# A change to a kernel

A Trainium2 kernel in raw Bass. Each change is traced through the code before it is run; then its result is given, and at the end why.

## The inputs

From the reference program:

~~~python
kernel_name = 'mk_gps_d1_gnn_r8_f9cb1d'
~~~

The reference program's inputs, by name, type and shape:

~~~text
x: float32 [1250, 1024]
src: int32 [40000]
dst: int32 [40000]
L0_gnn_W: float32 [1024, 1024]
L0_gnn_b: float32 [1024]
L0_mix_Wq: float32 [1024, 1024]
L0_mix_bq: float32 [1024]
L0_mix_Wk: float32 [1024, 1024]
L0_mix_bk: float32 [1024]
L0_mix_Wv: float32 [1024, 1024]
L0_mix_bv: float32 [1024]
L0_mix_Wo: float32 [1024, 1024]
L0_mix_bo: float32 [1024]
L0_ffn_clip_x: float32 [1]
L0_ffn_clip_down: float32 [1]
L0_ffn_w_gate: float32 [352, 1024]
L0_ffn_w_up: float32 [352, 1024]
L0_ffn_w_down: float32 [1024, 352]
~~~

## The kernel

This version passes the check below. Parts that the changes do not touch are left out, as marked.

~~~python
from contextlib import ExitStack
import concourse.bass as bass
from concourse import mybir
ALU = mybir.AluOpType
ACT = mybir.ActivationFunctionType
AX = mybir.AxisListType
F32 = mybir.dt.float32
F16 = mybir.dt.float16
BF16 = mybir.dt.bfloat16
I32 = mybir.dt.int32
U32 = mybir.dt.uint32
U16 = mybir.dt.uint16
I8 = mybir.dt.int8
P = 128
HALF = 512
N, D = 1250, 1024
T = -(-N // P)
LAST = N - (T - 1) * P
NP = T * P
K = D // P
# ... lines 21 to 23 left out
EC = 125
# ... lines 25 to 28 left out
G = 3
KV_GROUPS, LATE_GROUPS, Q_GROUPS = 4, 5, (16, 12)
GROUPS = T * KV_GROUPS + (T - 2) * LATE_GROUPS + sum(Q_GROUPS)
CP = GROUPS * G
FF = 352
FB = -(-FF // P)
FR = [min(P, FF - P * b) for b in range(FB)]
# ... lines 36 to 40 left out
NCH = [(0, 256), (256, 512), (768, 256), (1024, N - 1024)]
# ... lines 42 to 47 left out
def gps_layer(nc, x, src, dst, gnn_W, gnn_b, Wq, bq, Wk, bk, Wv, bv, Wo, bo,
              clip_x, clip_down, w_gate, w_up, w_down, out):
    with ExitStack() as ctx:
        def sb(name, shape, dt):
            return ctx.enter_context(nc.sbuf_tensor(name, shape, dt))
        def sems(*names):
            return {n: ctx.enter_context(nc.semaphore(n)) for n in names}
        bank = [ctx.enter_context(nc.psum_tensor(f"bank{i}", [P, HALF], F32)) for i in range(8)]
        proj, kv_acc, tp, agg = bank[0:2], bank[2:4], bank[4:6], bank[6:8]
        m_bank = tp + proj
        SLOT = K * HALF
        EXTRA = 8 * SLOT + 11 * D
        mem = sb("mem", [P, EXTRA + 2 * P + 1024 + 2 * D // 4 + FB * NP // 4], F32)
        def part(at, *dims, dt=F32):
            size = 1
            for d in dims:
                size *= d
            words = size * {F16: 2, BF16: 2, I8: 1}.get(dt, 4) // 4
            a = mem[:, at:at + words]
            if dt != F32:
                a = a.bitcast(dt)
            if len(dims) == 2:
                a = a.rearrange("p (a b) -> p a b", b=dims[1])
            if len(dims) == 3:
                a = a.rearrange("p (a b c) -> p a b c", b=dims[1], c=dims[2])
            return a
# ... lines 74 to 77 left out
        RAW = XIN + 2 * D
        w_raw = [part(0 if i == 1 else RAW, K, HALF) for i in range(8)]
        QT = RAW + SLOT
        qT = part(QT, T, 2 * K, P, dt=F16)
        k_t, v_t = [[part(QT + (2 * j + i) * HALF, HALF) for i in range(2)] for j in range(2)]
        bk_b, bv_b = [part(QT + 2 * D + i * D, D) for i in range(2)]
        e_src, e_dst = [part(QT + 4 * D + 3 * EC * i, 3, EC) for i in range(2)]
        e_tmp = part(QT + 4 * D + 6 * EC, 3, EC)
        bq_rows = part(QT + 6 * D, P)[0:K]
        XT = QT + T * D
# ... lines 88 to 100 left out
        at = 2 * D
# ... lines 102 to 104 left out
        at += FB * D // 2
        d_row = part(at, D)
        at += D
        ones_m = part(at, P)
        diag = part(at + P, 4, P)
        assert at + 5 * P <= 2 * SLOT
        C0 = XT
        H0 = 2 * SLOT
# ... lines 113 to 120 stand in the diff
        assert FB * NP * 3 // 2 + 4 * D <= T * D
        max_diag = part(EXTRA, 2, P)
        at = EXTRA + 2 * P
        q8 = [part(at + i * D // 4, D, dt=I8) for i in range(4)]
        at += D
        raw8 = [part(at + i * D // 4, D, dt=I8) for i in range(2)]
        at += 2 * D // 4
        h8 = part(at, FB, NP, dt=I8)
        counts = sb("counts", [P, NP * T], U16)
        keyT = sb("keyT", [P, CP + 2 * G], F32)
        loT = sb("loT", [P, CP + 2 * G], F32)
        base_row = sb("base_row", [1, CP], I32)
        iota_w = sb("iota_w", [P, G, WC], BF16)
        iota_p = sb("iota_p", [P, P], BF16)
        hot_dst_mem = sb("hot_dst", [P, D], BF16)
# ... lines 136 to 142 stand in the diff
        cols = sb("cols", [P, 256], F32)
        col_at = [0]
        def col(n=1):
# ... lines 146 to 151 left out
        mx, m_col, ones, s_d, rs_d, max_inv = col(T), col(), col(), col(), col(), col()
# ... lines 153 to 155 left out
        bq_c = sb("bq_c", [P, K], F32)
        clip = sb("clip", [P, 8], F32)
        flags = sb("flags", [1, 2], I32)
        ones_r = sb("ones_r", [1, P], F32)
# ... lines 160 to 166 stand in the diff
                  "m_hi", "m_lo", "max_col", "max_T")
        SB = sems("xb_in0", "xb_in1", "x_bias", "a_ready", "mix_full", "agg_full", "mix_moved", "agg_moved",
                  "b_var", "b_rstd", "b_max", "a_more", "a_more_used")
        SF = sems("raw_in0", "raw_in1", "wq_ready", "w16_ready", "wT_full", "wT_moved", "diag", "drow_full")
        SC = sems("clip_in", "c_step", "m_prev", "m_ready", "m_all", "exp", "silu_table", "h_max", "h_rs", "h_8", "hq_first", "d_row", "gus", "xn_columns", "affine", "q_ready", "qT_full",
# ... lines 172 to 189 left out
        def kv_halves(h, t, groups):
            half = 0 if isinstance(t, int) and (h, t) == (0, 2) else len(groups) // 2
            return groups[:half], groups[half:]
        def kv_groups(h, t, par):
            n, first = KV_GROUPS, (T * h + t - 2) * KV_GROUPS
            if h == 1 and not isinstance(t, int):
                n, first = LATE_GROUPS, T * KV_GROUPS + (t - 2) * LATE_GROUPS
            return [(first + i, (n * par + i) % 2) for i in range(n)]
        def q_groups(c, q, j):
            n = Q_GROUPS[c] // 8
            extra = Q_GROUPS[c] % 8 // 4
            first = T * KV_GROUPS + (T - 2) * LATE_GROUPS + sum(Q_GROUPS[:c]) + q * (Q_GROUPS[c] // 2)
            at = j * n + j // 2 * extra
            return [(first + at + i, (at + i) % 2) for i in range(n + extra * (j % 2))]
# ... lines 204 to 206 left out
        moves_of = [1 if kind == "gu" else 2 for kind, _, _ in pieces]
        UNIT = [(c, b) for c in range(len(NCH)) for b in range(FB)]
        HQ_PARTS = [(0, P), (P, P), (2 * P, 2 * P), (4 * P, 3 * P), (7 * P, 3 * P)]
        WEIGHTS_AFTER = {(1, K - 1): ((6, 0), (6, 1)), (2, 1): ((7, 0),), (2, 2): ((7, 1),)}
# ... lines 211 to 219 stand in the diff
        block = ctx.enter_context(nc.Block())
        @block.sync
        def _(sp):
# ... lines 223 to 251 stand in the diff
            load_w(2)
            load_x(3)
            for t in range(4, T):
                load_x(t, LAST if t == T - 1 else P)
            load_w(3)
            load_w(4)
            for i in (5, 6, 7):
                load_w(i)
            def load_wo(n):
                sp.dma_start(wo[n], Wo.rearrange("(k p) n -> p k n", p=P)[:, :, n * HALF:(n + 1) * HALF]).then_inc(SM[f"wo_in{n}"], 16)
            sp.wait_ge(SM["deg_full"], 1)
            sp.wait_ge(SM["max_col"], 1)
            load_wo(0)
            sp.wait_ge(S["g_full"], T)
            load_wo(1)
            sp.wait_ge(SM["prod_full"], PAIRS)
            sp.dma_start(gb_b, gnn_b.rearrange("(a n) -> a n", a=1).broadcast_to([P, D])).then_inc(SM["gb_in"], 16)
            sp.dma_start(x_t[0], x[0:P, :]).then_inc(SB["xb_in0"], 16)
            sp.dma_start(x_t[1], x[P:2 * P, :]).then_inc(SB["xb_in1"], 16)
            sp.wait_ge(SM["prod_full"], 2 * PAIRS)
            sp.dma_start(bo_b, bo.rearrange("(a n) -> a n", a=1).broadcast_to([P, D])).then_inc(SM["bo_in"], 16)
            def load_piece(i):
                kind, a, b = pieces[i]
                if i < 2:
                    sp.wait_ge(SM["prod_full"], 2 * PAIRS)
                else:
                    sp.wait_ge(SF["wq_ready"], i - 1)
                if kind == "gu":
                    sp.dma_start(raw[i % 2][0:FR[b], :], (w_gate, w_up)[a][b * P:b * P + FR[b], :]).then_inc(SF[f"raw_in{i % 2}"], 16)
# ... lines 281 to 285 left out
            for t in range(T - 2):
                for i in {6: (8, 9), 7: ()}.get(t, (t + 2,)):
                    load_piece(i)
                sp.wait_ge(SB["b_max"], t + 1)
                rows = LAST if t == T - 3 else P
                sp.dma_start(x_t[t % 2][0:rows, :], x[P * (t + 2):P * (t + 2) + rows, :]).then_inc(SB[f"xb_in{t % 2}"], 16)
            def store_out(t, rows):
                for n in range(2):
                    sp.wait_ge(SC[f"y_ready{n}"], t + 1)
                sp.dma_start(out[bass.ds(P * t, rows), :],
                             x2[0:rows, bass.ds(t, 1), :].rearrange("p a d -> p (a d)")).then_inc(SC["stored"], 16)
            with sp.Fori(0, T - 1) as t:
                store_out(t, P)
            store_out(T - 1, LAST)
            sp.wait_ge(SC["stored"], 16 * T)
# ... lines 301 to 307 stand in the diff
            pool.iota(iota_w[:, :, :], [[0, G], [1, WC]], base=0, channel_multiplier=0,
                      allow_small_or_imprecise_dtypes=True).then_inc(S["consts"], 1)
            pool.iota(iota_p[:, :], [[1, P]], base=0, channel_multiplier=0,
                      allow_small_or_imprecise_dtypes=True).then_inc(S["consts"], 1)
# ... lines 312 to 323 stand in the diff
                pool.wait_ge(S["adj_mm"], g + 1)
                pool.wait_ge(S["consts"], 3)
                one_hot_src(g + 2, i)
            pool.wait_ge(S["columns"], 2)
            pool.wait_ge(S["consts"], 3)
            one_hot_src(0, 0)
            one_hot_src(1, 1)
# ... lines 331 to 353 left out
            for t in range(T):
                s = slice(Y_DVE[t], D)
                pool.wait_ge(SC["y_moved"], 2 * t + 2)
                pool.wait_ge(S["consts"], 3)
                pool.tensor_tensor(x2[:, t, s], x2[:, t, s], y_t[t % 4][:, s], ALU.add).then_inc(SC["y_ready1"], 1)
        @block.tensor
        def _(pe):
            def transposes(t, par):
                pe.wait_ge(S["ln_done"], t + 1)
                for j in range(2):
                    if not (isinstance(t, int) and t == 0):
                        pe.wait_ge(S["xT_lo"], 2 * t + j - 1)
                        pe.wait_ge(S["xT_hi"], 2 * t + j - 1)
                    for k in range(4):
                        last = pe.transpose(tp[j][:, k * P:(k + 1) * P],
# ... lines 369 to 375 stand in the diff
                for c in range(G):
# ... lines 377 to 383 stand in the diff
                for at, (k, a, b) in enumerate(parts):
                    if fresh_x and (a, k) in ((0, 0), (0, 4), (1, 0), (1, 4)) and b == 0:
                        pe.wait_ge(S[("xT_hi", "xT_lo")[a]], 2 * t + k // 4 + 1)
                    if fresh_w and k in (0, 4) and a == 0:
                        pe.wait_ge(S[("w_hi", "w_lo")[b]], 2 * i + k // 4 + 1)
                    last = pe.matmul(o[:, :], xT[:, a * K + k, bass.ds(t * P, P)], w16[i][:, k, b, :],
# ... lines 390 to 395 stand in the diff
                s = T * h + t
                fixed = isinstance(t, int)
                rows = LAST if fixed and t == T - 1 else P
                pe.wait_ge(S["k_relu"], s + 1)
                pe.wait_ge(S["kv_evac"], 4 if fixed and s < 2 else 2 * s + 2)
                for p in range(4):
                    last = pe.matmul(kv_acc[h][:, p * P:(p + 1) * P], v_t[par][0:rows, p * P:(p + 1) * P],
                                     k_t[par][0:rows, p * P:(p + 1) * P], start=(fixed and t == 0 and p == 0),
                                     stop=(fixed and t == T - 1), skip_group_check=True)
# ... lines 405 to 412 stand in the diff
            transposes(2, 0)
            pe.wait_ge(S["kv_evac"], 2)
            node_unit(1, 1, proj[1], S["kv_full"])
# ... lines 416 to 418 left out
            for b, (c0, n) in enumerate(EB):
                pe.transpose(agg[0][0:EC, c0:c0 + n], e_dst[0:n, b, :], ident[0:n, 0:n])
# ... lines 421 to 423 left out
            pe.wait_ge(S["bias_in"], 48)
            pe.transpose(tp[0][:, C:C + K], bq_rows, ident[0:K, 0:K]).then_inc(S["edges_T"], 1)
            def tile(h, t, par, t2):
                s = T * h + t
                fixed = isinstance(t, int)
                beside_k, beside_v = kv_halves(h, t, kv_groups(h, t, par))
                pe.wait_ge(S["kv_evac"], 2 * s - 1)
# ... lines 431 to 437 left out
                if h == 0 and not (fixed and t == T - 1):
                    if fixed and t == 2:
                        pe.wait_ge(S["columns"], 5)
                    transposes(t + 1, 1 - par)
                pe.wait_ge(S["kv_evac"], 2 * s)
                node_unit(2 * h + 1, t, proj[1], S["kv_full"], beside_v, fresh_w=(h == 1 and fixed and t == 0))
            kv_tiles(pe, tile)
            def q_blocks(c, q):
                t0, n = QCH[c]
                for j in range(4):
                    if isinstance(q, int) and (c, q, j) == (0, 0, 1):
                        pe.wait_ge(S["kv_evac"], 4 * T)
                    pe.wait_ge(S["q_lo"], K * c + 4 * q + j + 1)
                    groups = q_groups(c, q, j) if c < 2 else []
                    for k in range(K):
                        for a, b in ((0, 0), (1, 0), (0, 1)):
                            w_q = w16_q[:, bass.ds(2 * K * q + 2 * k + b, 1), j * P:(j + 1) * P]
                            last = pe.matmul(proj[j % 2][:, 0:n * P], w_q.rearrange("p a n -> p (a n)"),
                                             xT[:, a * K + k, t0 * P:(t0 + n) * P],
                                             start=(k == 0 and a == b), stop=(k == K - 1 and b == 1))
                        if k == K - 1:
                            last.then_inc(S["q_full"], 1)
# ... lines 460 to 464 left out
            pe.wait_ge(S["kv_evac"], 4 * T - 1)
            pe.wait_ge(S["w_lo"], 12)
# ... lines 467 to 480 left out
            def g_tile(h, t, par):
                if not (isinstance(t, int) and h == 0):
                    pe.wait_ge(S["h_lo"], T * h + t - 1)
                node_unit(6 + h, t, proj[par], S["g_full"])
            pe.wait_ge(S["w_lo"], 14)
            pe.wait_ge(S["q_lo"], 3 * K + 1)
            g_tile(0, 0, 0)
            pe.wait_ge(SM["sources"], 1)
            for n in range(T):
                last = pe.matmul(agg[0][:, n:n + 1], sources[:, n * P:(n + 1) * P], ones, start=True, stop=True,
                                 skip_group_check=True)
            last.then_inc(SM["deg_full"], 1)
            pe.wait_ge(SM["max_col"], 1)
            pe.transpose(agg[1][0:1, 0:P], m_col, ident[:, :]).then_inc(SM["max_T"], 1)
            pe.wait_ge(S["q_lo"], 3 * K + 2)
            g_tile(0, 1, 1)
            pe.wait_ge(S["w_lo"], 16)
# ... lines 498 to 502 left out
            for n in range(2):
                pe.wait_ge(SM[f"wo_in{n}"], 16)
                for p in range(PAIRS):
# ... lines 506 to 508 left out
                    elif i == 2:
                        pe.wait_ge(S["h_lo"], 2 * T)
                    pe.matmul(m_bank[i % 4][:, :], kvs[:, p, :], wo[n][:, p, :], start=True,
                              stop=True).then_inc(SM["prod_full"], 1)
            def piece(i):
# ... lines 514 to 519 stand in the diff
                    n = FR[b]
                    for k in range(K):
                        last = pe.transpose(o[:, k * P:k * P + n], raw16[i % 2][0:n, k * P:(k + 1) * P], ident16[0:n, 0:n])
                else:
                    for j in range(FB):
                        n = FR[j]
                        for k in range(2):
                            last = pe.transpose(o[0:n, (2 * j + k) * P:(2 * j + k + 1) * P],
                                                raw16[i % 2][:, k * FF + j * P:k * FF + j * P + n], ident16[:, :])
                last.then_inc(SF["wT_full"], 1)
# ... lines 530 to 536 left out
            def tile_b(t, par, t2):
# ... lines 538 to 540 left out
                def aggregate(n, fresh):
                    for s, b in agg_matmuls:
                        last = pe.matmul(agg[n][:, :], a_t[par][:, s, :], h16[:, s, b * D + n * HALF:b * D + (n + 1) * HALF],
# ... lines 544 to 558 left out
                for n in range(2):
# ... lines 560 to 563 left out
                    for k in range(K):
                        for a, b in ((0, 0), (0, 1), (1, 0)):
                            q_k = qT[:, bass.ds(t, 1), a * K + k, :].rearrange("p a n -> p (a n)")
                            last = pe.matmul(proj[n][:, :], q_k, m16[b][:, k, n * HALF:(n + 1) * HALF],
                                             start=(k == 0 and a == b), stop=(k == K - 1 and a == 1))
                    last.then_inc(SB["mix_full"], 1)
# ... lines 570 to 578 left out
            pe.matmul(bank[2][:, P:P + LAST], ones_m[0:LAST, :], max_diag[0:LAST, 1, 0:LAST], start=True,
                      stop=True).then_inc(SC["m_all"], 1)
            def xq_tile(t):
                o = tp[t % 2][:, :].bitcast(BF16)
                pe.wait_ge(SC["q_ready"], t + 1)
# ... lines 584 to 590 stand in the diff
                (c0, w), n = NCH[c], FR[b]
                pair = (bank[0:2], bank[6:8])[u % 2]
                pe.wait_ge(SC["qT_moved"], -(-(c0 + w) // P))
                if u >= 2:
                    pe.wait_ge(SC["silu"], u - 1)
                    pe.wait_ge(SC["up_moved"], u - 1)
                for m in range(2):
                    for k in range(K):
                        last = pe.matmul(pair[m][0:n, 0:w], wguT[:, 2 * k + m, b * P:b * P + n],
                                         xqT[:, k, c0:c0 + w], start=(k == 0), stop=(k == K - 1))
                    last.then_inc(SC["gate_full"], 1)
# ... lines 602 to 606 left out
            for t in range(T):
# ... lines 608 to 611 left out
                for n in range(2):
                    if t >= 4:
                        pe.wait_ge(SC["y_moved"], 2 * t + n - 7)
                    for b in range(FB):
                        r = FR[b]
                        last = pe.matmul(y_bank[2 * (t % 4) + n][:, :], hq[0:r, b, t * P:(t + 1) * P],
                                         wdT[0:r, b, n * HALF:(n + 1) * HALF], start=(b == 0), stop=(b == FB - 1))
                    last.then_inc(SC["y_full"], 1)
        @block.scalar
        def _(act):
            def xT_high(t):
                for j in range(2):
                    act.wait_ge(S["xT_full"], 2 * t + j + 1)
                    act.wait_ge(S["consts"], 1)
                    act.activation(xT[:, 4 * j:4 * j + 4, bass.ds(t * P, P)], tp[j][:, :].rearrange("p (k n) -> p k n", n=P),
                                   ACT.Copy, scale=X_UP).then_inc(S["xT_hi"], 1)
            def weight_high(i, c):
                act.wait_ge(S[f"w_in{i}_{c}"], 16)
                if i == 2:
                    act.wait_ge(S["w_lo"], 4)
                elif i >= 4:
                    act.wait_ge(S["kv_full"], 4 * T if i >= 6 else 2 * T)
                act.activation(w16[i][:, 4 * c:4 * c + 4, 0, :], w_raw[i][:, 4 * c:4 * c + 4, :], ACT.Copy,
                               scale=W_UP).then_inc(S["w_hi"], 1)
            def relu_k(s, par):
                act.wait_ge(S["kv_evac"], s + 1 if isinstance(s, int) and s < 2 else 2 * s + 1)
                act.activation(k_t[par], k_t[par], ACT.Relu).then_inc(S["k_relu"], 1)
            weight_high(0, 0)
# ... lines 640 to 664 stand in the diff
                    act.activation(qT[:, t0:t0 + n, m, :], o.rearrange("p (t n) -> p t n", n=P),
                                   ACT.Copy).then_inc(S["q_hi"], 1)
                    for i in WEIGHTS_AFTER.get((c, m), ()):
                        weight_high(*i)
            act.wait_ge(SC["clip_in"], 32)
            act.activation(clip[:, 2:4], clip[:, 0:2], ACT.Exp, scale=-1.0).then_inc(SC["exp"], 1)
            for h in range(2):
                with act.Fori(0, T // 2) as t2:
                    for par in range(2):
                        t = 2 * t2 + par
                        act.wait_ge(S["g_full"], T * h + t + 1)
                        act.wait_ge(SM["dinv"], 3)
                        act.activation(h16[:, bass.ds(t, 1), h * HALF:(h + 1) * HALF].rearrange("p a n -> p (a n)"),
                                       proj[par][:, :], ACT.Copy, scale=dinv_up[:, bass.ds(t, 1)]).then_inc(S["h_hi"], 1)
            for i in range(2 * PAIRS):
                n, p = i // PAIRS, i % PAIRS
                act.wait_ge(SM["prod_full"], i + 1)
                act.activation(m16[0][:, p, n * HALF:(n + 1) * HALF], m_bank[i % 4][:, :], ACT.Copy).then_inc(SM["m_hi"], 1)
            act.wait_ge(SC["c_step"], 1)
            def piece16(i):
                rows, columns = (FR[pieces[i][2]], D) if pieces[i][0] == "gu" else (P, 2 * FF)
# ... lines 686 to 707 left out
            for j in range(2):
                act.activation(d_row[:, j * HALF:(j + 1) * HALF], kv_acc[j][:, :], ACT.Copy).then_inc(SC["d_row"], 1)
            act.activation(clip[:, 7:8], clip[:, 6:7], ACT.Silu).then_inc(SC["silu_table"], 1)
            def affine(t):
                if t >= 4:
                    act.wait_ge(SC["q_ready"], t - 3)
                act.activation(q8[t % 4], x2[:, t, :], ACT.Identity, bias=xn_shift[:, t:t + 1],
                               scale=xn_scale[:, t:t + 1]).then_inc(SC["affine"], 1)
            def xq_tile(t):
                act.wait_ge(SC["qT_full"], t + 1)
# ... lines 718 to 725 stand in the diff
                act.wait_ge(SC["gate_full"], 2 * u + 1)
                if u == 0:
                    act.wait_ge(SC["gus"], 1)
                if u >= 2:
                    act.wait_ge(SC["up_moved"], u - 1)
                act.activation(sg[0:n, u % 2, 0:w], (bank[0], bank[6])[u % 2][0:n, 0:w], ACT.Silu,
                               scale=gus[0:n, b:b + 1]).then_inc(SC["silu"], 1)
            act.wait_ge(SC["xn_columns"], 1)
            affine(1)
# ... lines 735 to 740 stand in the diff
                act.wait_ge(SC["h_8"], i + 1)
                act.activation(hq[:, :, c0:c0 + w], h8[:, :, c0:c0 + w], ACT.Copy).then_inc(SC["hq"], 1)
        @block.vector
        def _(dve):
            steps = [0]
            def step(ins):
                steps[0] += 1
                ins.then_inc(S["dve_step"], 1)
                dve.wait_ge(S["dve_step"], steps[0])
            def deviation(n, par, n2):
                x_n = x_in[par]
                dve.wait_ge(S[f"x_in{par}"], 16 * n2 + 16)
                for h in range(2):
                    dve.bn_stats(stats[:, h, :], x_n[:, h * HALF:(h + 1) * HALF]).then_inc(S["ln_step"], 1)
                dve.drain()
                dve.bn_aggr(mv, stats[:, :, :].rearrange("p a b -> p (a b)")).then_inc(S["ln_step"], 1)
                dve.wait_ge(S["ln_step"], 3 * n + 3)
                dve.tensor_scalar(var_eps, mv[:, 1:2], EPS, None, ALU.add).then_inc(S["var_ready"], 1)
            def normalise(n, par):
                dve.wait_ge(S["rstd_ready"], n + 1)
                dve.tensor_scalar(x_in[par], x_in[par], mv[:, 0:1], rstd, ALU.subtract, ALU.mult).then_inc(S["ln_done"], 1)
            def layernorm(n, par, n2):
                deviation(n, par, n2)
                normalise(n, par)
# ... lines 765 to 770 left out
            def weight_low(i, c):
                dve.wait_ge(S["w_hi"], 2 * i + 1 + c)
                s = slice(4 * c, 4 * c + 4)
                dve.scalar_tensor_tensor(w16[i][:, s, 1, :], w_raw[i][:, s, :], W_UP, w16[i][:, s, 0, :], ALU.mult,
                                         ALU.subtract).then_inc(S["w_lo"], 1)
            def kv_evac(h, t, j, par):
                s = T * h + t
                o, b = ((k_t, bk_b), (v_t, bv_b))[j]
                if isinstance(t, int) and s < 2:
                    dve.wait_ge(S["kv_full"], 2 * j + s + 1)
                    dve.wait_ge(S["bias_in"], 48)
                    acc = proj[s]
                else:
                    if j == 0:
                        dve.wait_ge(S["kv_done"], s - 1)
                    dve.wait_ge(S["kv_full"], 2 * s + j + 1)
                    acc = proj[j]
                dve.scalar_tensor_tensor(o[par], acc[:, :], 1.0 / (X_UP * W_UP), b[:, h * HALF:(h + 1) * HALF],
                                         ALU.mult, ALU.add).then_inc(S["kv_evac"], 1)
# ... lines 790 to 792 left out
            for c, value in ((ones, 1.0), (exponent, -0.5), (half_neg, -0.5)):
                step(dve.memset(c, value))
            step(dve.memset(ones_r[:, :], 1.0))
            step(dve.memset(keyT[:, C:], -1.0))
            step(dve.memset(loT[:, C:], 0.0))
            step(dve.memset(base_row[:, C:], 0))
            dve.nop().then_inc(SC["c_step"], 1)
# ... lines 800 to 815 stand in the diff
            step(dve.tensor_reduce(e_min[:, 0:3], dst_i, AX.X, ALU.min))
            step(dve.tensor_reduce(e_span[:, 0:3], dst_i, AX.X, ALU.max))
            step(dve.tensor_tensor(e_span[:, 0:3], e_span[:, 0:3], e_min[:, 0:3], ALU.subtract))
            step(dve.tensor_tensor(e_dst, dst_i, lowest, ALU.subtract))
            step(dve.tensor_scalar(tile_i, src_i, 7, None, ALU.logical_shift_right))
            step(dve.scalar_tensor_tensor(e_dst, e_dst, float(T), tile_i, ALU.mult, ALU.add))
# ... lines 822 to 838 stand in the diff
            dve.tensor_copy(loT[0:EC, 0:C], agg[1][0:EC, 0:C]).then_inc(S["columns"], 1)
            dve.tensor_copy(keyT[0:EC, 0:C], agg[0][0:EC, 0:C]).then_inc(S["columns"], 1)
            dve.tensor_copy(bq_c[:, :], tp[0][:, C:C + K]).then_inc(S["columns"], 1)
            dve.tensor_reduce(flags[:, 0:1], tp[1][0:1, 0:C], AX.X, ALU.max).then_inc(S["columns"], 1)
            dve.wait_ge(S["columns"], 5)
            def one_hot_dst(g, i):
                key = keyT[0:EC, bass.ds(g * G, G)].rearrange("p (g a) -> p g a", a=1).broadcast_to([EC, G, WC])
                dve.tensor_tensor(hot_dst[0:EC, i], iota_w[0:EC], key, ALU.is_equal).then_inc(S["hot_dst_ready"], 1)
            def count(g, i):
                dve.wait_ge(S["adj_mm"], g + 1)
                _, starts = nc.values_load_multi_w_load_instructions(
                    base_row[0:1, bass.ds(g * G, G)], engines=[mybir.EngineType.DVE], min_val=0, max_val=(N - 1) * T,
                    skip_runtime_bounds_check_because="base_row is clamped to these bounds")
                for k in range(G):
                    c, at = g * G + k, starts[k]
# ... lines 854 to 861 left out
            def tile(h, t, par, t2):
                fixed = isinstance(t, int)
                beside_k, beside_v = kv_halves(h, t, kv_groups(h, t, par))
# ... lines 865 to 886 left out
            def q_low(c, m, acc):
                t0, n = QCH[c]
                dve.wait_ge(S["q_hi"], K * c + m + 1)
                high, low = [qT[:, t0:t0 + n, bass.ds(m + a * K, 1), :] for a in range(2)]
                dve.tensor_tensor(low, acc[:, 0:n * P].rearrange("p (t a n) -> p t a n", a=1, n=P), high,
                                  ALU.subtract).then_inc(S["q_lo"], 1)
            for c in range(2):
                with dve.Fori(0, 2) as q:
                    for j in range(4):
                        for g, i in q_groups(c, q, j):
                            count(g, i)
                        q_low(c, 4 * q + j, proj[j % 2])
                for i in LOWS_AFTER.get((c, K - 1), ()):
                    weight_low(*i)
            for m in range(4):
                q_low(2, m, proj[m % 2])
# ... lines 903 to 909 stand in the diff
                    dve.drain()
                    dve.tensor_scalar(keyT[0:EC, :], keyT[0:EC, :], float(-WC), None, ALU.add)
                    dve.tensor_scalar(base_row[:, :], base_row[:, :], float(WC), float(N * T), ALU.add, ALU.min)
                    dve.drain()
                    with dve.Fori(0, C) as c:
                        dve.tensor_scalar(hot_dst[0:EC, 0, 0, :], iota_w[0:EC, 0, :], keyT[0:EC, bass.ds(c, 1)],
# ... lines 916 to 918 left out
                        at = dve.value_load(base_row[0:1, bass.ds(c, 1)], min_val=0, max_val=N * T)
# ... lines 920 to 924 left out
            dve.wait_ge(S["w_lo"], 16)
# ... lines 926 to 942 left out
            dve.wait_ge(S["kv_done"], 2 * T)
# ... lines 944 to 995 left out
            def tile_b(t, par, t2):
# ... lines 997 to 1052 left out
                if t == T - 2:
                    dve.drain()
                    step(dve.tensor_reduce(m_col, mx[:, 0:T - 1], AX.X, ALU.max))
                    dve.tensor_scalar(max_diag[:, 0, :], ident[:, :], m_col, None, ALU.mult).then_inc(SC["m_prev"], 1)
            over_tiles(tile_b)
            def broadcast_max(i, columns):
                dve.wait_ge(SC["m_all"], i + 1)
                step(dve.tensor_reduce(m_col, bank[2][:, 0:columns], AX.X, ALU.max))
                step(dve.reciprocal(max_inv, m_col))
            dve.wait_ge(SB["b_max"], T)
            broadcast_max(0, P + LAST)
# ... lines 1064 to 1076 stand in the diff
                c, b = UNIT[u]
                (c0, w), n = NCH[c], FR[b]
                dve.wait_ge(SC["up_moved"], u + 1)
                dve.tensor_reduce(mh[0:n, u:u + 1], hT[0:n, b, c0:c0 + w], AX.X, ALU.max,
                                  apply_absolute_value=True).then_inc(SC["h_max"], 1)
            def up(u):
                c, b = UNIT[u]
                (c0, w), n = NCH[c], FR[b]
                if u == 0:
                    dve.wait_ge(SC["gus"], 1)
                dve.wait_ge(SC["gate_full"], 2 * u + 2)
                dve.wait_ge(SC["silu"], u + 1)
# ... lines 1089 to 1098 stand in the diff
            step(dve.tensor_reduce(m_col, mh, AX.X, ALU.max))
            dve.tensor_scalar(max_diag[:, 0, :], ident[:, :], m_col, None, ALU.mult).then_inc(SC["m_ready"], 1)
            broadcast_max(1, P)
# ... lines 1102 to 1106 left out
            for t in range(T):
# ... lines 1108 to 1115 left out
                dve.wait_ge(SC["y_moved"], 2 * t + (1 if Y_DVE[t] <= HALF else 2))
# ... lines 1117 to 1134 left out
~~~

## The check

Each version is built for the chip and then run in the instruction-level simulator with its race detector on. The run must end, and the outputs must be finite and agree with the reference within bounds. A version can fail by a data race, a semaphore race, a deadlock, NaN or inf, wrong values, a read of memory that it has not written, or a refusal by the build. The simulator fills memory that was never written with NaN and refuses most reads of bytes that still belong to an earlier tile. The race detector takes semaphore waits and drains, with what follows from them, as order. Queue order serves between TensorE's matmuls and transposes, except in the row-tile case below; on another engine it does not order a compute instruction's write after an earlier compute instruction's read, whatever the distance. It also counts as data races, when nothing orders them, two engines on one PSUM bank and 32-partition quadrant, reads included; two matmuls from different row tiles of one tiling mode into one bank and quadrant; and two Pool instructions in which different Q7 cores both read or both write the same 16 partitions, the cores being counted from each operand's start partition. A wait on an engine's compute instruction covers its earlier compute instructions. Most reads of SBUF or PSUM bytes last written under another tensor's name are refused, padding included.

## Change 1, to the kernel above

~~~diff
--- before.py
+++ after.py
@@ -113,8 +113,8 @@
         xqT = part(C0, K, NP, dt=BF16)
         C0 += K * NP // 2
         sg = part(C0, 2, HALF)
-        q16 = [part(C0 + 3 * D + i * D // 2, D, dt=BF16) for i in range(2)]
-        assert C0 + 4 * D <= XT + T * D
+        q16 = [part(C0 + D + i * D // 2, D, dt=BF16) for i in range(4)]
+        assert C0 + 3 * D <= XT + T * D
         hT = part(H0, FB, NP)
         hq = part(H0 + FB * NP, FB, NP, dt=BF16)
         y_t = [part(H0 + FB * NP * 3 // 2 + i * D, D) for i in range(4)]
@@ -136,7 +136,8 @@
         hot_dst = hot_dst_mem[:, 0:2 * G * WC].rearrange("p (i g w) -> p i g w", i=2, g=G)
         raw16 = [part(XT + 2 * SLOT + T * P, D, dt=BF16), hot_dst_mem[:, :]]
         hot_src = sb("hot_src", [P, 2, G, P], BF16)
-        src_col = sb("src_col", [P, 2, G], F32)
+        src_col = sb("src_col", [P, 2, G - 1], F32)
+        src_gap = sb("src_gap", [P, 2, P], BF16)
         ident = sb("ident", [P, P], F32)
         ident16 = sb("ident16", [P, P], BF16)
         stats = sb("stats", [P, 2, 6], F32)
@@ -160,7 +161,7 @@
         S = sems("consts", "pool_step", "edges_in", "bias_in", "x_in0", "x_in1", "dve_step",
                  *[f"w_in{i}_{c}" for i in range(8) for c in range(2)], "ln_step", "var_ready", "rstd_ready", "edges_ready",
                  "edges_T", "columns", "scratch_set", "ln_done", "xT_full", "xT_hi", "xT_lo", "w_hi", "w_lo", "kv_full", "kv_evac",
-                 "k_relu", "kv_done", "q_full", "q_relu", "q_hi", "q_lo", "g_full", "h_hi", "h_lo", "hot_dst_ready",
+                 "k_relu", "kv_done", "q_full", "src_gap", "hot_src_act", "counts_diag", "q_relu", "q_hi", "q_lo", "g_full", "h_hi", "h_lo", "hot_dst_ready",
                  "hot_src_ready", "adj_mm", "adj_added", "counts_set")
         SE = sems("e_hot", "e_mm")
         SM = sems("wo_in0", "wo_in1", "gb_in", "bo_in", "kvs", "sources", "deg_full", "deg_ready", "dinv", "prod_full",
@@ -211,9 +212,12 @@
         LOWS_AFTER = {(1, K - 1): ((6, 0),), (2, 0): ((6, 1),), (2, 1): ((7, 0),), (2, 2): ((7, 1),)}
         Q = [("q", t) for t in range(T)]
         U = [("u", u) for u in range(len(UNIT))]
-        PE_FFN = Q[:2] + U[:1] + Q[2:4] + U[1:2] + Q[4:5] + U[2:3] + Q[5:6] + U[3:4] + Q[6:7] + U[4:5] + Q[7:8] + U[5:7] + Q[8:9] + U[7:8] + Q[9:] + U[8:]
-        DVE_FFN = Q[:4] + U[:1] + Q[4:5] + U[1:2] + Q[5:6] + U[2:3] + Q[6:7] + U[3:4] + Q[7:8] + U[4:5] + Q[8:9] + U[5:6] + Q[9:] + U[6:]
-        AFFINE_AFTER = {0: 5, 2: 7, 4: 9}
+        PE_FFN = (Q[:2] + U[:1] + Q[2:4] + U[1:2] + Q[4:6] + U[2:4] + Q[6:7] + U[4:5] + Q[7:8] + U[5:7] + Q[8:9] + U[7:8]
+                  + Q[9:] + U[8:])
+        DVE_FFN = (Q[:4] + U[:1] + Q[4:5] + U[1:2] + Q[5:6] + U[2:3] + Q[6:7] + U[3:4] + Q[7:8] + U[4:6] + Q[8:9] + U[6:7]
+                   + Q[9:] + U[7:])
+        AFFINE_AFTER = {("u", 2): 7, ("u", 4): 9}
+        ON_ACT = (1, 7, 9)
         def weights_beside(h, t):
             return {(0, T - 2): 2, (0, T - 1): 3, (1, 0): 4, (1, 1): 5}.get((h, t)) if isinstance(t, int) else None
         y_bank = bank[0:2] + bank[6:8] + bank[2:6]
@@ -223,29 +227,32 @@
             halves = [(w, h) for h, ws in ((0, (Wk, Wv)), (1, (Wk, Wv)), (0, (Wq,)), (1, (Wq,)), (0, (gnn_W,)), (1, (gnn_W,)))
                       for w in ws]
             def load_w(i):
-                w, h = halves[i]
                 for c in range(2):
-                    if i >= 2:
-                        sp.wait_ge(S["w_lo"], c + 1 if i == 2 else 2 * i - 1 + c)
-                    sp.dma_start(w_raw[i][:, 4 * c:4 * c + 4, :],
-                                 w.rearrange("(k p) n -> p k n", p=P)[:, 4 * c:4 * c + 4, h * HALF:(h + 1) * HALF]
-                                 ).then_inc(S[f"w_in{i}_{c}"], 16)
+                    sp.wait_ge(S["w_lo"], c + 1 if i == 2 else 2 * i - 1 + c)
+                    load_half(i, c)
             def load_x(t, rows=P):
                 if t >= 2:
                     sp.wait_ge(S["xT_full"], 2 * t - 2)
                 sp.dma_start(x_in[t % 2][0:rows, :], x[t * P:t * P + rows, :]).then_inc(S[f"x_in{t % 2}"], 16)
+            def load_half(i, c):
+                w, h = halves[i]
+                sp.dma_start(w_raw[i][:, 4 * c:4 * c + 4, :],
+                             w.rearrange("(k p) n -> p k n", p=P)[:, 4 * c:4 * c + 4, h * HALF:(h + 1) * HALF]
+                             ).then_inc(S[f"w_in{i}_{c}"], 16)
             load_x(0)
-            load_w(0)
+            load_half(0, 0)
             load_x(1)
+            load_half(0, 1)
+            load_half(1, 0)
+            load_half(1, 1)
+            for b_sb, b in ((bk_b, bk), (bv_b, bv)):
+                sp.dma_start(b_sb, b.rearrange("(a n) -> a n", a=1).broadcast_to([P, D])).then_inc(S["bias_in"], 16)
+            sp.dma_start(bq_rows, bq.rearrange("(k p) -> k p", p=P)).then_inc(S["bias_in"], 16)
             sp.wait_ge(S["scratch_set"], 2)
             for e, a in ((e_dst.bitcast(I32), dst), (e_src.bitcast(I32), src)):
                 ev = a.rearrange("(c e) -> c e", e=EC)
                 sp.dma_start(e[:, 0:2, 0:EC], ev[0:2 * P].rearrange("(b p) e -> p b e", p=P)).then_inc(S["edges_in"], 16)
                 sp.dma_start(e[0:EB[2][1], 2, 0:EC], ev[2 * P:C]).then_inc(S["edges_in"], 16)
-            load_w(1)
-            for b_sb, b in ((bk_b, bk), (bv_b, bv)):
-                sp.dma_start(b_sb, b.rearrange("(a n) -> a n", a=1).broadcast_to([P, D])).then_inc(S["bias_in"], 16)
-            sp.dma_start(bq_rows, bq.rearrange("(k p) -> k p", p=P)).then_inc(S["bias_in"], 16)
             for i, factor in enumerate((clip_x, clip_down)):
                 sp.dma_start(clip[:, i:i + 1], factor.rearrange("(a n) -> a n", a=1).broadcast_to([P, 1])).then_inc(SC["clip_in"], 16)
             load_x(2)
@@ -301,7 +308,6 @@
         @block.gpsimd
         def _(pool):
             pool.memset(ident[:, :], 0.0).then_inc(S["pool_step"], 1)
-            pool.memset(counts[:, :].bitcast(U32), 0).then_inc(S["counts_set"], 1)
             pool.wait_ge(S["pool_step"], 1)
             pool.affine_select(out=ident[:, :], in_=ident[:, :], compare_op=ALU.not_equal, fill=1.0, base=0,
                                pattern=[[-1, P]], channel_multiplier=1).then_inc(S["consts"], 1)
@@ -312,12 +318,26 @@
             def inverse_deviation(n):
                 pool.wait_ge(S["var_ready"], n + 1)
                 pool.tensor_tensor(rstd, var_eps, exponent, ALU.pow).then_inc(S["rstd_ready"], 1)
-            for n in range(4):
-                inverse_deviation(n)
+            inverse_deviation(0)
+            inverse_deviation(1)
+            pool.wait_ge(S["ln_done"], 2)
+            words = counts[:, :].bitcast(U32)
+            for i in range(5):
+                n = NP * T // 10
+                pool.memset(words[:, i * n:(i + 1) * n], 0).then_inc(S["counts_set"], 1)
+            pool.wait_ge(S["consts"], 3)
+            pool.wait_ge(S["counts_set"], 5)
+            by_node = counts[:, :].rearrange("p (n s) -> p s n", s=T)
+            for t in range(T):
+                r = P if t < T - 1 else LAST
+                pool.tensor_copy(by_node[:, t, t * P:t * P + r], ident[:, 0:r]).then_inc(S["counts_diag"], 1)
+            pool.tensor_copy(ident16[:, :], ident[:, :]).then_inc(S["counts_diag"], 1)
+            inverse_deviation(2)
+            inverse_deviation(3)
             def one_hot_src(g, i):
-                pool.tensor_copy(src_col[0:EC, i, :], loT[0:EC, bass.ds(g * G, G)])
+                pool.tensor_copy(src_col[0:EC, i, :], loT[0:EC, bass.ds(g * G, G - 1)])
                 pool.drain()
-                for c in range(G):
+                for c in range(G - 1):
                     pool.tensor_scalar(hot_src[0:EC, i, c, :], iota_p[0:EC, :], src_col[0:EC, i, c:c + 1], None,
                                        ALU.is_equal).then_inc(S["hot_src_ready"], 1)
             def after_group(g, i):
@@ -369,7 +389,8 @@
                                             x_in[par][:, (4 * j + k) * P:(4 * j + k + 1) * P], ident[:, :])
                     last.then_inc(S["xT_full"], 1)
             def count_group(g, i):
-                pe.wait_ge(S["hot_src_ready"], G * (g + 1))
+                pe.wait_ge(S["hot_src_ready"], (G - 1) * (g + 1))
+                pe.wait_ge(S["hot_src_act"], g + 1)
                 pe.wait_ge(S["hot_dst_ready"], g + 1)
                 if not (isinstance(g, int) and g < 2):
                     pe.wait_ge(S["adj_added"], G * (g - 1))
@@ -377,7 +398,7 @@
                     last = pe.matmul(agg[i][:, c * WC:(c + 1) * WC], hot_src[0:EC, i, c, :], hot_dst[0:EC, i, c, :],
                                      start=(c == 0), stop=True, skip_group_check=True)
                 last.then_inc(S["adj_mm"], 1)
-            def node_unit(i, t, o, signal, groups=(), fresh_x=False, fresh_w=False):
+            def node_unit(i, t, o, signal, groups=(), fresh_x=False, fresh_w=False, next_x=None):
                 parts = [(k, a, b) for k in range(K) for a, b in ((0, 0), (0, 1), (1, 0))]
                 if fresh_x or fresh_w:
                     parts = [(k, a, b) for a, b in ((0, 0), (1, 0), (0, 1)) for k in range(K)]
@@ -390,6 +411,8 @@
                                      start=(at == 0), stop=(at == len(parts) - 1))
                     if at == len(parts) - 1:
                         last.then_inc(signal, 1)
+                    if next_x and at + 1 == 2 * K:
+                        transposes(*next_x)
                     if at + 1 in GROUP_AT[len(groups)]:
                         count_group(*groups[GROUP_AT[len(groups)].index(at + 1)])
             def kv_product(h, t, par):
@@ -405,8 +428,7 @@
                 last.then_inc(S["kv_done"], 1)
             pe.wait_ge(S["consts"], 1)
             transposes(0, 0)
-            node_unit(0, 0, proj[0], S["kv_full"], fresh_x=True, fresh_w=True)
-            transposes(1, 1)
+            node_unit(0, 0, proj[0], S["kv_full"], fresh_x=True, fresh_w=True, next_x=(1, 1))
             node_unit(0, 1, proj[1], S["kv_full"], fresh_x=True)
             pe.wait_ge(S["kv_evac"], 1)
             node_unit(1, 0, proj[0], S["kv_full"], fresh_w=True)
@@ -514,6 +536,8 @@
                 kind, a, b = pieces[i]
                 o = tp[i % 2][:, :].bitcast(BF16)
                 pe.wait_ge(SF["w16_ready"], i + 1)
+                if i == 0:
+                    pe.wait_ge(S["counts_diag"], T + 1)
                 if i >= 2:
                     pe.wait_ge(SF["wT_moved"], sum(moves_of[:i - 1]))
                 if kind == "gu":
@@ -584,7 +608,7 @@
                 if t >= 2:
                     pe.wait_ge(SC["qT_moved"], t - 1)
                 for k in range(K):
-                    last = pe.transpose(o[:, k * P:(k + 1) * P], q16[t % 2][:, k * P:(k + 1) * P], ident16[:, :])
+                    last = pe.transpose(o[:, k * P:(k + 1) * P], q16[t % 4][:, k * P:(k + 1) * P], ident16[:, :])
                 last.then_inc(SC["qT_full"], 1)
             def gate_up(u):
                 c, b = UNIT[u]
@@ -640,25 +664,48 @@
             xT_high(0)
             weight_high(0, 1)
             weight_high(1, 0)
+            weight_high(1, 1)
             xT_high(1)
-            weight_high(1, 1)
             relu_k(0, 0)
             relu_k(1, 1)
             xT_high(2)
+            def one_hot_src(g, i):
+                act.activation(src_gap[0:EC, i, :], iota_p[0:EC, :], ACT.Abs, bias=loT[0:EC, bass.ds(g * G + G - 1, 1)],
+                               scale=-1.0).then_inc(S["src_gap"], 1)
+                act.wait_ge(S["src_gap"], g + 1)
+                act.activation(hot_src[0:EC, i, G - 1, :], src_gap[0:EC, i, :], ACT.Relu, bias=ones[0:EC],
+                               scale=-1.0).then_inc(S["hot_src_act"], 1)
+            def after_group(g, i):
+                act.wait_ge(S["adj_mm"], g + 1)
+                one_hot_src(g + 2, i)
+            act.wait_ge(S["columns"], 2)
+            act.wait_ge(S["consts"], 3)
+            act.wait_ge(SC["c_step"], 1)
+            one_hot_src(0, 0)
+            one_hot_src(1, 1)
             def tile(h, t, par, t2):
                 fixed = isinstance(t, int)
+                beside_k, beside_v = kv_halves(h, t, kv_groups(h, t, par))
                 i = weights_beside(h, t)
+                for g in beside_k:
+                    after_group(*g)
                 relu_k(T * h + t, par)
                 if h == 0 and not (fixed and t == T - 1):
                     xT_high(t + 1)
                 if i:
                     weight_high(i, 0)
+                for g in beside_v[:-1]:
+                    after_group(*g)
+                if i:
                     weight_high(i, 1)
+                after_group(*beside_v[-1])
             kv_tiles(act, tile)
             act.wait_ge(S["kv_done"], 2 * T)
             for c, (t0, n) in enumerate(QCH):
                 for m in range(K):
                     o = proj[m % 2][:, 0:n * P]
+                    for g, i in q_groups(c, m // 4, m % 4) if c < 2 else ():
+                        after_group(g, i)
                     act.wait_ge(S["q_full"], K * c + m + 1)
                     act.activation(o, o, ACT.Relu, bias=bq_c[:, m:m + 1], scale=1.0 / (X_UP * W_UP)).then_inc(S["q_relu"], 1)
                     act.wait_ge(S["q_relu"], K * c + m + 1)
@@ -718,8 +765,6 @@
                 act.activation(xqT[:, :, t * P:(t + 1) * P],
                                tp[t % 2][:, :].bitcast(BF16).rearrange("p (k n) -> p k n", n=P),
                                ACT.Copy).then_inc(SC["qT_moved"], 1)
-                if t in AFFINE_AFTER:
-                    affine(AFFINE_AFTER[t])
             def silu(u):
                 c, b = UNIT[u]
                 w, n = NCH[c][1], FR[b]
@@ -735,6 +780,8 @@
             affine(3)
             for what, i in PE_FFN:
                 xq_tile(i) if what == "q" else silu(i)
+                if (what, i) in AFFINE_AFTER:
+                    affine(AFFINE_AFTER[what, i])
             act.wait_ge(SC["h_rs"], 1)
             for i, (c0, w) in enumerate(HQ_PARTS[1:]):
                 act.activation(h8[:, :, c0:c0 + w], hT[:, :, c0:c0 + w], ACT.Copy, scale=rs_d).then_inc(SC["h_8"], 1)
@@ -800,16 +847,15 @@
             dve.nop().then_inc(S["q_lo"], 2)
             dve.nop().then_inc(SB["a_more_used"], 1)
             layernorm(0, 0, 0)
+            deviation(1, 1, 0)
+            weight_low(0, 0)
+            normalise(1, 1)
             xT_low(0)
-            weight_low(0, 0)
-            layernorm(1, 1, 0)
             weight_low(0, 1)
+            weight_low(1, 0)
             xT_low(1)
+            weight_low(1, 1)
             kv_evac(0, 0, 0, 0)
-            weight_low(1, 0)
-            weight_low(1, 1)
-            layernorm(2, 0, 1)
-            kv_evac(0, 1, 0, 1)
             dve.wait_ge(S["edges_in"], 64)
             dst_i, src_i, tile_i = e_dst.bitcast(I32), e_src.bitcast(I32), e_tmp.bitcast(I32)
             lowest = e_min[:, 0:3].rearrange("p (b a) -> p b a", a=1).broadcast_to([P, 3, EC])
@@ -822,17 +868,15 @@
             step(dve.tensor_scalar(tile_i, src_i, P - 1, None, ALU.bitwise_and))
             step(dve.tensor_copy(e_src, tile_i))
             dve.nop().then_inc(S["edges_ready"], 1)
+            layernorm(2, 0, 1)
+            kv_evac(0, 1, 0, 1)
             kv_evac(0, 0, 1, 0)
             xT_low(2)
             layernorm(3, 1, 1)
-            dve.wait_ge(S["counts_set"], 1)
+            kv_evac(0, 1, 1, 1)
+            dve.wait_ge(S["counts_diag"], T)
             dve.wait_ge(S["consts"], 3)
             by_node = counts[:, :].rearrange("p (n s) -> p n s", s=T)
-            for t in range(T):
-                r = P if t < T - 1 else LAST
-                step(dve.tensor_copy(by_node[:, t * P:t * P + r, t], ident[:, 0:r]))
-            step(dve.tensor_copy(ident16[:, :], ident[:, :]))
-            kv_evac(0, 1, 1, 1)
             dve.wait_ge(S["edges_T"], 1)
             dve.tensor_scalar(base_row[:, 0:C], tp[0][0:1, 0:C], float(T), float((N - 1) * T), ALU.mult,
                               ALU.min).then_inc(S["columns"], 1)
@@ -903,7 +947,7 @@
                 for i in LOWS_AFTER.get((2, m), ()):
                     weight_low(*i)
             dve.wait_ge(S["adj_added"], CP)
-            dve.wait_ge(S["hot_src_ready"], G * (GROUPS + 2))
+            dve.wait_ge(S["hot_src_ready"], (G - 1) * (GROUPS + 2))
             span = dve.value_load(flags[0:1, 0:1], min_val=0, max_val=N)
             with dve.If(span >= W):
                 with dve.Fori(1, WINDOWS) as k:
@@ -1064,13 +1108,13 @@
             step(dve.tensor_scalar(xn, ln, max_inv, clip[:, 6:7], ALU.mult, ALU.mult))
             dve.nop().then_inc(SC["xn_columns"], 1)
             def xq_tile(t):
-                if t % 2 == 0:
+                if t in ON_ACT:
+                    dve.wait_ge(SC["affine"], ON_ACT.index(t) + 1)
+                else:
                     step(dve.tensor_scalar(q8[t % 4], x2[:, t, :], xn_scale[:, t:t + 1], xn_shift[:, t:t + 1], ALU.mult, ALU.add))
-                else:
-                    dve.wait_ge(SC["affine"], t // 2 + 1)
-                if t >= 2:
-                    dve.wait_ge(SC["qT_full"], t - 1)
-                dve.tensor_copy(q16[t % 2], q8[t % 4]).then_inc(SC["q_ready"], 1)
+                if t >= 4:
+                    dve.wait_ge(SC["qT_full"], t - 3)
+                dve.tensor_copy(q16[t % 4], q8[t % 4]).then_inc(SC["q_ready"], 1)
             xq_tile(0)
             dve.tensor_scalar(gus, wsc[:, 0:2 * FB], m_col, clip[:, 4:5], ALU.mult, ALU.mult).then_inc(SC["gus"], 1)
             def h_max(u):
@@ -1089,10 +1133,7 @@
                 dve.scalar_tensor_tensor(hT[0:n, b, c0:c0 + w], (bank[1], bank[7])[u % 2][0:n, 0:w],
                                          gus[0:n, FB + b:FB + b + 1], sg[0:n, u % 2, 0:w], ALU.mult,
                                          ALU.mult).then_inc(SC["up_moved"], 1)
-                if u > 0:
-                    h_max(u - 1)
-                if u == len(UNIT) - 1:
-                    h_max(u)
+                h_max(u)
             for what, i in DVE_FFN[1:]:
                 xq_tile(i) if what == "q" else up(i)
             dve.wait_ge(SC["h_max"], len(UNIT))
~~~

### Trace

1. The hunks in order.
- `q16` becomes four buffers at `C0 + D`, with a new assert.
- `src_col` has G-1 columns; `src_gap` is new.
- Semaphores `src_gap`, `hot_src_act` and `counts_diag` are new.
- `PE_FFN`, `DVE_FFN` and `AFFINE_AFTER` change; `ON_ACT = (1, 7, 9)` is new.
- SP reorders the first weight, bias and edge loads.
- Pool clears `counts` in five pieces, writes the diagonal and `ident16`, and makes two one-hot columns of three.
- PE waits for `hot_src_act`, puts `transposes(1, 1)` inside the first unit, waits `counts_diag` in `piece(0)`, and reads `q16[t % 4]`.
- ACT reorders the prologue, makes the third one-hot column, and issues affines by `AFFINE_AFTER[what, i]`.
- DVE reorders the prologue, drops the diagonal, and changes `xq_tile` and `h_max`.

2. `q16` space. With `xqT` taking 8*1280/2 = 5120 words, `sg` 1024 words and `q16` 4*512 = 2048 words, `q16` ends exactly at `C0 + 3D`. The first write follows `broadcast_max(0)`, whose `m_all` wait covers PE's earlier mix matmuls. The buffers are disjoint.

3. Third one-hot column. ACT computes |lo - iota| and then Relu(1 - gap), all integers below 256 and so exact in bf16. Does ACT read written bytes? `columns` >= 2 covers `loT[0:EC, 0:C]`, since `base_row` is the first increment and `loT` the second. `c_step` covers the padding and `ones`; `consts` >= 3 covers `iota_p`. The Abs for group g+2 rewrites `src_gap[i]` after the Relu of g. ACT waits `adj_mm` >= g+1, and PE had waited `hot_src_act` >= g+1 before that, so the order holds. The same wait protects `hot_src[.., G-1, ..]` from PE's read.

4. Can the new PE wait deadlock? Tile (0,2) has no k groups and four v groups, 0 to 3. One-hots 0 and 1 come from the prologue; `after_group(0)` then supplies 2 after `relu_k` and `xT_high(3)`, whose transposes PE issues before the v unit. In a middle tile with groups a, a+1 | a+2, a+3, group a+3 needs `after_group(a+1)`, issued before `relu_k`. At (0,9), `weight_high(3, 1)` delays only the last group's successor. No cycle appears in the printed lines; DVE's tile body is left out.

5. Prologue. DVE runs layernorm 0, deviation 1, `weight_low(0,0)`, normalise 1, `xT_low(0)`. Is `mv` overwritten while normalise(0) still reads it? The `dve.drain()` before `bn_aggr` closes that. For `rstd`, Pool's second write waits `var_ready` >= 2, issued after that drain. PE's inserted transposes need `ln_done` 2 and `xT_lo` 1 and 2, all supplied before DVE's `weight_low(0, 1)`, so PE can reach the (0,1) parts. ACT's `xT_high(1)` now follows w_hi 4; that needs only its DMA. Edge loads wait for `scratch_set`, and DVE waits `edges_in` after `kv_evac(0,0,0,0)`, whose bias loads are already issued.

6. Pool counts. Five pieces of 1280 words make 6400 = 1280*10/2. The copies wait `counts_set` >= 5. In `by_node[:, t, t*P:t*P+r]` the last tile has r = 98, columns 1152 to 1249, at flat (t*128+p)*10+t, which is the self-loop. DVE waits `counts_diag` >= 10; PE waits 11 for `ident16`. Pool's deviations 2 and 3 follow without waiting on anything later.

7. Space grows by 512 - 8 = 504 bytes for these two tensors. Some sizes are left out, so a total cannot be formed.

8. FFN affines. The ACT code after `xn_columns` reads
`affine(1)`, then `affine(3)` (a context line of the diff, so unchanged), then the loop over `PE_FFN` with `AFFINE_AFTER = {("u", 2): 7, ("u", 4): 9}`.
ACT therefore issues affines for tiles 1, 3, 7, 9, and `SC["affine"]` reads 1, 2, 3, 4 after them. DVE's set is `ON_ACT = (1, 7, 9)`: it waits for 1 at t=1, 2 at t=7 and 3 at t=9.

9. Is tile 3 then made twice? On DVE, t=3 is not in `ON_ACT`, so it runs `step(dve.tensor_scalar(q8[t % 4], x2[:, t, :], ...))`, a write of `q8[3]`. ACT's `affine(3)` skips its wait, because t >= 4 is false, and also writes `q8[3]`. ACT starts that after `xn_columns` >= 1. DVE reaches t=3 through tiles 0, 1 and 2; the only wait on ACT among them is `affine` >= 1 at t=1, which covers `affine(1)` alone. `qT_full` is not waited for before t=4. Nothing orders the two writes, nor ACT's write against DVE's `tensor_copy(q16[3], q8[3])`.

10. The offset continues. At t=7 DVE waits `affine` >= 2, which `affine(3)` supplies, while `affine(7)` writing `q8[3]` brings 3. DVE may read `q8[3]` before tile 7 is in it. At t=9 it waits for 3, supplied by `affine(7)`, while `affine(9)` brings 4 and writes `q8[1]`. If timing is unlucky this also gives wrong values.

11. Remaining FFN places. `q16[t % 4]` is rewritten at t=4 after `qT_full` >= 1, correct for four buffers. `h_max(u)` right after `up(u)` waits `up_moved` >= u+1. DVE waits silu(u), issued by ACT in `PE_FFN` order; before u=4, PE has done q0 to q6 and DVE q0 to q7, so no cycle shows.

12. The earliest and most certain fault is the unordered double write of `q8[3]` by ScalarE and VectorE, which exists on every schedule. The wrong semaphore counts for tiles 7 and 9 are unordered accesses of the same kind and come later. The race detector is forecast to report a data race.

Verdict before the run: it fails with a data race (chance of passing: 4 in 100).

### Result

The version failed with a data race.

~~~text
RaceCondition: Single-core race (core 0)
WRITE(mem) without proper synchronization with prior op WRITE(mem) which is Activation instruction #390, but this WRITE is only synchronized with Activation instructions through #389.
Prior Instruction I-7498 : ACT Activation out=[dt.int8@mem_set+180224:[[187136, 128], [1, 1024]]] in=[dt.float32@mem_set+24576:[[46784, 128], [1, 1024]], dt.float32@cols_set+58:[[256, 128], [1, 1]], dt.float32@cols_set+48:[[256, 128], [1, 1]], 0] func=ActivationFunctionType.Identity  update:S[affine]++1
Current Instruction I-11185 : DVE TensorScalarPtr out=[dt.int8@mem_set+180224:[[187136, 128], [1, 1024]]] in=[dt.float32@mem_set+24576:[[46784, 128], [1, 1024]], dt.float32@cols_set+48:[[256, 128], [1, 1]], dt.float32@cols_set+58:[[256, 128], [1, 1]]] op0=AluOpType.mult reverse0=False op1=AluOpType.add reverse1=False apply_transpose=False is_tensor_scalar_addr=False is_scalar_tensor_tensor=False is_tensor_tensor_scan=False negate_second_output=False  update:S[dve_step]++1
~~~

## Trying a fix

Step 9 found it: ACT I-7498 is `affine(3)`, number 390, and DVE I-11185 is tile 3's `tensor_scalar`, both writing `q8[3]` at 180224. `ON_ACT = (1, 7, 9)` omits tile 3. Listing it supplies the wait and corrects step 10's counts; `affine(3)` stays on ACT.

~~~diff
--- before.py
+++ after.py
@@ -218,5 +218,5 @@
                    + Q[9:] + U[7:])
         AFFINE_AFTER = {("u", 2): 7, ("u", 4): 9}
-        ON_ACT = (1, 7, 9)
+        ON_ACT = (1, 3, 7, 9)
         def weights_beside(h, t):
             return {(0, T - 2): 2, (0, T - 1): 3, (1, 0): 4, (1, 1): 5}.get((h, t)) if isinstance(t, int) else None
~~~

DVE no longer writes tile 3 and waits for `affine` counts 1, 2, 3 and 4 at tiles 1, 3, 7 and 9, matching ACT's order. ACT's waits `q_ready` >= 4 and 6 protect the reused buffers. The printed orders let ACT reach `affine(7)` after u2 and `affine(9)` after u4 before DVE needs them, so no cycle shows. Space is unchanged. A second fault in later, left-out code is the remaining risk, judged small. Chance of passing: 91 in 100.

The patched version passed the check.

The run confirms the forecast in the simulator; the patched version was not run on a chip. The patch cures the fault: `q8[3]` now has one producer for tile 3, and VectorE waits for it before its copy. The change's lines disagree about tile 3: `ON_ACT` gives it to VectorE, while the kept call `affine(3)` leaves it on ScalarE. The patch settles this for ScalarE, as before the change, and leaves every other line of the change in place. The other place to mend is that call, whose removal would leave tile 3 to VectorE.

## Why change 1 failed

By the check's rule, only semaphore waits, drains and what follows from them order writes by two engines. Before the change, VectorE wrote no odd tile itself and waited for `t // 2 + 1`, which is 2 at tile 3.

The hazard is real in kind, since the Trainium skill's overview says engines run independently. Harm on a chip is unclear. Both writers quantize the same row with the same scale and shift, so any difference would come from rounding.

The trace in hindsight. The forecast was right, and step 9 decided it.

Step 10 is false in "DVE may read `q8[3]` before tile 7 is in it" and in the same claim for tile 9. `DVE_FFN` puts tile 7 after `up(3)`, which waits `silu` >= 4. ScalarE issues `affine(7)` after `silu(2)` and before `silu(3)`, so that wait covers it. Tile 9 follows `up(6)`, which waits `silu` >= 7, after `affine(9)`. Its last sentence, "If timing is unlucky this also gives wrong values", falls with them. Step 12 repeats the claim as "unordered accesses of the same kind"; there are none at those tiles. The counts were indeed one too low for their own tiles, and the patched version restores them.

Steps 4 and 7 rested partly on left-out lines. The passing run settles, for the simulator, their deadlock and space doubts.

To carry over. When a change moves a tile from one engine to another, check that no line of the old engine, in a prologue or in a loop, still produces it, and recount the shared semaphore. Before calling a count that is too low a race, look for another wait on the consuming engine that already covers the producer.
